# A change to a kernel

A Trainium2 kernel in Tile for eight cores. Each change is traced through the code before it is run; then its result is given, and at the end why.

## The inputs

From the reference program:

~~~python
kernel_name = 'mk_xattn_seq_d2_seqx_r4_8c29da'
~~~

The reference program's inputs, by name, type and shape, before any split over the cores:

~~~text
x: bfloat16 [2, 512, 320]
ctx_768: bfloat16 [2, 1024, 192]
L0_xattn_w_q: bfloat16 [320, 320]
L0_xattn_w_k: bfloat16 [192, 320]
L0_xattn_w_v: bfloat16 [192, 320]
L0_xattn_w_k_dis: bfloat16 [192, 320]
L0_xattn_w_v_dis: bfloat16 [192, 320]
L0_xattn_w_out: bfloat16 [320, 320]
L0_xattn_b_out: bfloat16 [320]
L1_xattn_Wq: bfloat16 [320, 320]
L1_xattn_Wk: bfloat16 [192, 320]
L1_xattn_Wv: bfloat16 [192, 320]
L1_xattn_Wo: bfloat16 [320, 320]
L1_xattn_bo: bfloat16 [320]
~~~

## The kernel

This version passes the check below.

~~~python
import contextlib
import concourse.bass as bass
from concourse import mybir
from concourse.kernels.custom_comms.operand import get_peer_info
from concourse.libnrt import PhysicalAddress, logical_to_physical_core_id
BF = mybir.dt.bfloat16
F32 = mybir.dt.float32
ALU = mybir.AluOpType
ACT = mybir.ActivationFunctionType
ET = mybir.EngineType
PS = bass.MemoryType.PSUM
EC = [(0, 112), (112, 112), (224, 96)]
SHIFT = 48.0
LOW, HIGH = 1e-33, 1e29
def input_shard_spec():
    return {
        "x": ("core_a", ("core_b", "hbm"), None),
        "ctx_768": ("core_a", None, None),
    }
def kernel(tc, ins, outs):
    nc = tc.nc
    out = outs[0]
    x, ctx = ins["x"], ins["ctx_768"]
    ctx0 = ctx[0, :, :]
    with (
        tc.tile_pool(name="const", bufs=1) as cp,
        tc.tile_pool(name="work", bufs=1) as wp,
        tc.tile_pool(name="pt", bufs=15) as ptp,
        tc.manual_schedule(),
        contextlib.ExitStack() as stack,
        contextlib.ExitStack() as kv_done,
    ):
        x_sb = cp.tile([128, 320], BF, name="x_sb")
        tok = cp.tile([128, 192], BF, name="tok")
        wq0 = cp.tile([112, 3, 320], BF, name="wq0")
        wkd = cp.tile([96, 2, 320], BF, name="wkd")
        wk0 = cp.tile([96, 2, 320], BF, name="wk0")
        wvd = cp.tile([96, 2, 320], BF, name="wvd")
        wv0 = cp.tile([96, 2, 320], BF, name="wv0")
        wout = cp.tile([80, 4, 320], BF, name="wout")
        ctx_sb = cp.tile([128, 2, 192], BF, name="ctx_sb")
        wk1 = cp.tile([96, 2, 384], BF, name="wk1")
        wq1 = cp.tile([112, 3, 384], BF, name="wq1")
        wv1 = cp.tile([96, 2, 320], BF, name="wv1")
        wo = cp.tile([128, 3, 320], BF, name="wo")
        b0 = cp.tile([128, 320], BF, name="b0")
        sel1 = cp.tile([128, 128], BF, name="sel1")
        sel0 = cp.tile([128, 128], BF, name="sel0")
        k_sl = [cp.tile([128, 3, 256], BF, name=f"k{d}") for d in range(4)]
        v_sl = [cp.tile([128, 2, 20, 17], BF, name=f"v{d}") for d in range(4)]
        every = cp.tile([128, 8, 320], BF, name="every")
        kbd = cp.tile([120, 3, 4, 48], BF, name="kbd")
        vbd = cp.tile([80, 4, 2, 48], BF, name="vbd")
        def rows(eng, t, w):
            eng.dma_start(out=t[:, 0:2, 0:320], in_=w[0:224, :].rearrange("(c p) e -> p c e", p=112))
            eng.dma_start(out=t[0:96, 2, 0:320], in_=w[224:320, :])
        def dcs(eng, t, w):
            eng.dma_start(out=t[:, :, 0:320], in_=w[:, :].rearrange("(c p) e -> p c e", p=96))
        zero = cp.tile([128, 512], BF, name="zero")
        ones = cp.tile([128, 512], BF, name="ones")
        ot = cp.tile([128, 3, 128], BF, name="ot")
        eps = cp.tile([128, 512], BF, name="eps")
        tot = cp.tile([128, 4], BF, name="tot")
        ident = cp.tile([128, 128], BF, name="ident")
        nc.vector.memset(zero[:], 0.0)
        nc.vector.memset(tok[64:128, :], 0.0)
        nc.vector.memset(tok[32:64, :], 0.0)
        nc.vector.memset(b0[:], 0.0)
        nc.scalar.preload_act_table_set("natural_log_exp_and_others")
        quarter = nc.scalar.partition_id() % 4
        nc.sync.dma_start(out=x_sb[:], in_=x[0, :, :])
        nc.gpsimd.dma_start(out=tok[0:32, :], in_=ctx0[0:32, :])
        nc.gpsimd.dma_start(out=tok[32:48, :], in_=ctx0[1008:1024, :])
        nc.gpsimd.memset(ident[:], 1.0)
        nc.gpsimd.affine_select(out=ident[:], in_=ident[:], compare_op=ALU.is_equal, fill=0.0, base=0,
                                pattern=[[-1, 128]], channel_multiplier=1)
        rows(nc.sync, wq0, ins["L0_xattn_w_q"])
        dcs(nc.sync, wkd, ins["L0_xattn_w_k_dis"])
        dcs(nc.sync, wk0, ins["L0_xattn_w_k"])
        dcs(nc.sync, wvd, ins["L0_xattn_w_v_dis"])
        dcs(nc.sync, wv0, ins["L0_xattn_w_v"])
        nc.sync.dma_start(out=wout[:], in_=ins["L0_xattn_w_out"][:, :].rearrange("(c p) e -> p c e", p=80))
        nc.vector.memset(ones[:], 1.0)
        mq = cp.tile([128, 8], F32, name="mq")
        nc.gpsimd.memset(mq[:], 1.0)
        nc.gpsimd.affine_select(out=mq[:], in_=mq[:], compare_op=ALU.is_ge, fill=0.0, base=0,
                                pattern=[[-16, 8]], channel_multiplier=1)
        nc.gpsimd.affine_select(out=mq[:], in_=mq[:], compare_op=ALU.is_ge, fill=0.0, base=15,
                                pattern=[[16, 8]], channel_multiplier=-1)
        mqp = cp.tile([128, 2], F32, name="mqp")
        m3 = cp.tile([120, 3], F32, name="m3")
        nc.gpsimd.memset(m3[:], 1.0)
        nc.gpsimd.affine_select(out=m3[:], in_=m3[:], compare_op=ALU.is_ge, fill=0.0, base=0,
                                pattern=[[-40, 3]], channel_multiplier=1)
        nc.gpsimd.affine_select(out=m3[:], in_=m3[:], compare_op=ALU.is_ge, fill=0.0, base=39,
                                pattern=[[40, 3]], channel_multiplier=-1)
        b16 = cp.tile([96, 6], BF, name="b16")
        nc.gpsimd.memset(b16[:], 2.0)
        nc.gpsimd.memset(b16[:, 2:3], 1.0)
        nc.gpsimd.memset(b16[:, 5:6], 1.0)
        nc.gpsimd.affine_select(out=b16[:], in_=b16[:], compare_op=ALU.is_ge, fill=0.0, base=0,
                                pattern=[[-16, 6]], channel_multiplier=1)
        nc.gpsimd.affine_select(out=b16[:], in_=b16[:], compare_op=ALU.is_ge, fill=0.0, base=15,
                                pattern=[[16, 6]], channel_multiplier=-1)
        nc.vector.memset(vbd[:, 2:4, :, :], 0.0)
        nc.vector.memset(ot[64:128, 0, :], 0.0)
        nc.vector.memset(ctx_sb[:, 0, 0:1], 0.0)
        nc.vector.memset(wo[64:128, 0, :], 0.0)
        nc.gpsimd.memset(eps[:].bitcast(F32), 0.0)
        nc.gpsimd.memset(eps[0:1, 0:340].rearrange("p (h d) -> p h d", d=17)[:, :, 16:17], 1e-36)
        nc.vector.memset(sel0[:], 0.0)
        nc.vector.memset(sel0[0:1, :], 1.0)
        nc.gpsimd.affine_select(out=sel1[:], in_=ones[:, 0:128], compare_op=ALU.is_equal, fill=0.0, base=-1,
                                pattern=[[0, 128]], channel_multiplier=1)
        nc.vector.memset(kbd[:, 0, 3, :], 0.0)
        nc.vector.memset(kbd[:, 1, 0, :], 0.0)
        nc.vector.memset(wk1[:, :, 320:384], 0.0)
        nc.vector.memset(wq1[:, :, 320:384], 0.0)
        nc.vector.memset(v_sl[0][:, :, :, 16:17], 1.0)
        nc.scalar.dma_start(out=ctx_sb[:], in_=ctx0[bass.ds(quarter * 256, 256), :].rearrange("(p b) c -> p b c", b=2))
        nc.sync.dma_start(out=b0[0:1, :], in_=ins["L0_xattn_b_out"][:].unsqueeze(0))
        nc.sync.dma_start(out=b0[1:2, :], in_=ins["L1_xattn_bo"][:].unsqueeze(0))
        dcs(nc.sync, wk1, ins["L1_xattn_Wk"])
        rows(nc.sync, wq1, ins["L1_xattn_Wq"])
        dcs(nc.sync, wv1, ins["L1_xattn_Wv"])
        def open_exchange():
            nonlocal kv
            nc.gpsimd.memset(every[:].rearrange("p r e -> p (r e)").bitcast(F32), 0.0)
            kv = kv_done.enter_context(tc.collective(
                replica_groups=[list(range(8))], sems=8,
                shared_outs=[t[:] for d in (1, 2, 3) for t in (k_sl[d], v_sl[d])] + [every[:]]))
            w1o = ins["L1_xattn_Wo"]
            nc.sync.dma_start(out=wo[0:64, 0, :], in_=w1o[0:64, :])
            for c, p0, p1 in ((1, 0, 64), (1, 64, 128), (2, 0, 64), (2, 64, 96), (2, 96, 128)):
                nc.sync.dma_start(out=wo[p0:p1, c, :], in_=w1o[128 * c - 64 + p0:128 * c - 64 + p1, :])
        kv = None
        xt = wp.tile([112, 3, 128], BF, name="xt")
        tokT = wp.tile([96, 2, 3, 16], BF, name="tokT")
        qt = wp.tile([120, 3, 128], BF, name="qt")
        e0t = wp.tile([96, 4, 128], BF, name="e0t")
        r0 = wp.tile([128, 4, 6], BF, name="r0")
        r16 = wp.tile([128, 4, 6, 16], BF, name="r16")
        p0 = wp.tile([96, 4, 128], BF, name="p0")
        vw = wp.tile([96, 4, 320], BF, name="vw")
        ctxT = wp.tile([96, 2, 256], BF, name="ctxT")
        x1t = wp.tile([112, 3, 128], BF, name="x1t")
        qp = wp.tile([128, 3, 2, 2, 64], BF, name="qp")
        def q1_mm(ps, m, qs=slice(0, 128)):
            for j in (0, 2, 1):
                n = EC[j][1]
                nc.tensor.matmul(ps, lhsT=wq1[0:n, j, m * 128:(m + 1) * 128], rhs=x1t[0:n, j, qs],
                                 start=j == 0, stop=j == 1)
        psX = stack.enter_context(tc.tile_pool(name="psX", bufs=2, space=PS))
        def mbank(shape, dt=F32):
            return psX.tile(shape, dt, name="m", tag="m")
        with tc.tile_pool(name="psF", bufs=2, space=PS) as psF, tc.tile_pool(name="psG", bufs=4, space=PS) as psG:
            def fbank(shape, dt=F32):
                return psF.tile(shape, dt, name="f", tag="f")
            def bank(shape, dt=F32):
                return psG.tile(shape, dt, name="g", tag="g")
            junk = mbank([128, 512])
            def warm(n, cols=512):
                for _ in range(n):
                    nc.tensor.matmul(junk[:, 0:cols], lhsT=zero[:, 0:128], rhs=zero[:, 0:cols], start=True, stop=True)
            warm(4)
            warm(1, 48)
            for j, (e0, n) in enumerate(EC):
                xps = bank([112, 128], BF)
                nc.tensor.transpose(xps[0:n, :], x_sb[:, e0:e0 + n], ident[:])
                (nc.vector.tensor_copy if j == 1 else nc.scalar.copy)(xt[0:n, j, :], xps[0:n, :])
            nc.vector.reduce_sum(mqp[:], mq[:].rearrange("p (a k) -> p k a", k=2), axis=mybir.AxisListType.X)
            open_exchange()
            warm(3, 128)
            HC = [(0, 120), (120, 120), (240, 80)]
            qps = [fbank([120, 2, 128]), fbank([80, 1, 128])]
            def q0_mm(j, ms):
                n = EC[j][1]
                for m in ms:
                    c0, w = HC[m]
                    nc.tensor.matmul(qps[m // 2][:, m % 2, :], lhsT=wq0[0:n, j, c0:c0 + w], rhs=xt[0:n, j, :],
                                     start=j == 0 and m != 1, stop=j == 2 and m != 0, skip_group_check=True)
            q0_mm(0, (0, 1))
            tps = bank([96, 2, 128], BF)
            for c in range(2):
                nc.tensor.transpose(tps[:, c, :], tok[:, c * 96:(c + 1) * 96], ident[:])
            nc.vector.tensor_copy(tokT[:], tps[:, :, 0:48].rearrange("p c (s t) -> p c s t", t=16))
            q0_mm(1, (0, 1))
            q0_mm(2, (0, 1))
            nc.scalar.copy(qt[:, 0:2, :], qps[0][:])
            DIS, ANAT = slice(0, 3, 2), slice(1, 2)
            def tok_mm(ps, w, c0, n, ts):
                for c in range(2):
                    nc.tensor.matmul(ps[:, ts, :], lhsT=w[:, c, c0:c0 + n], rhs=tokT[:, c, ts, :],
                                     start=c == 0, stop=c == 1)
            def spread(out, ps, n):
                rs = slice(0, 40 * n)
                k = out.shape[1]
                nc.vector.tensor_tensor(out, ps.rearrange("p m s t -> p m (s t)").unsqueeze(2).broadcast_to([40 * n, k, n, 48]),
                                        m3[rs, 0:n].unsqueeze(1).unsqueeze(3).broadcast_to([40 * n, k, n, 48]), op=ALU.mult)
            kps = [bank([w, 1, 3, 16]) for _, w in HC]
            def k0_chunk(m):
                c0, w = HC[m]
                tok_mm(kps[m][:, 0], wkd, c0, w, slice(0, 3))
                tok_mm(kps[m][:, 0], wk0, c0, w, ANAT)
                h0 = int(m == 1)
                spread(kbd[0:w, m:m + 1, h0:h0 + w // 40, :], kps[m][:], w // 40)
            k0_chunk(0)
            k0_chunk(1)
            for j in range(3):
                q0_mm(j, (2,))
            nc.scalar.copy(qt[0:80, 2, :], qps[1][:, 0, :])
            k0_chunk(2)
            del kps
            del qps
            PAIRS = [[(0, 0)], [(0, 2), (1, 0)], [(1, 2)], [(2, 0)]]
            def s0_mm(out, m, swap=False):
                for i, (c, b) in enumerate(PAIRS[m]):
                    w = HC[c][1]
                    k, q = kbd[0:w, c, b:b + 2, :].rearrange("p h t -> p (h t)"), qt[0:w, c, :]
                    if swap:
                        k, q = q, k
                    nc.tensor.matmul(out, lhsT=k, rhs=q, start=i == 0, stop=i == len(PAIRS[m]) - 1)
            def s0_half(hf):
                s = fbank([96, 2, 128])
                for i in range(2):
                    s0_mm(s[:, i, :], 2 * hf + i)
                nc.scalar.activation(e0t[:, 2 * hf:2 * hf + 2, :], s[:], ACT.Exp, scale=float(40 ** -0.5))
            def l_half(hf):
                for i in range(2 * hf, 2 * hf + 2):
                    nc.tensor.matmul(lps[hf][:, i - 2 * hf, :], lhsT=e0t[:, i, :], rhs=b16[:], start=True, stop=True)
            def recip(hf):
                ms = slice(2 * hf, 2 * hf + 2)
                with nc.allow_low_precision("bf16 softmax normaliser"):
                    nc.vector.reciprocal(r0[:, ms, :], lps.pop(hf)[:])
            def r_half(hf):
                ms = slice(2 * hf, 2 * hf + 2)
                nc.vector.tensor_copy(r16[:, ms, :, :], r0[:, ms, :].unsqueeze(3).broadcast_to([128, 2, 6, 16]))
            def v0_mm(ps, w, ms, ts):
                for i, m in enumerate(ms):
                    tok_mm(ps[:, i], w, m * 80, 80, ts)
            vps = [bank([80, 2, 3, 16]) for _ in range(2)]
            def v0_half(hf):
                ms = (2 * hf, 2 * hf + 1)
                v0_mm(vps[hf], wvd, ms, DIS)
                v0_mm(vps[hf], wv0, ms, ANAT)
            v0_half(0)
            s0_half(0)
            s0_half(1)
            spread(vbd[:, 0:2, :, :], vps[0][:], 2)
            v0_half(1)
            lps = {0: bank([128, 2, 6])}
            cps = [mbank([96, 2, 128], BF) for _ in range(2)]
            def ctx_copy(c):
                nc.scalar.copy(ctxT[:, c, :], cps.pop(0)[:].rearrange("p b k -> p (b k)"))
            for c in range(2):
                for b in range(2):
                    nc.tensor.transpose(cps[c][:, b, :], ctx_sb[:, b, c * 96:(c + 1) * 96], ident[:])
            ctx_copy(0)
            def k1_chunks(ms, bank=bank):
                ps = bank([128, len(ms), 256])
                for i, m in enumerate(ms):
                    for c in range(2):
                        nc.tensor.matmul(ps[:, i, :], lhsT=wk1[:, c, m * 128:(m + 1) * 128], rhs=ctxT[:, c, :],
                                         start=c == 0, stop=c == 1)
                return lambda: nc.scalar.copy(k_sl[0][:, ms[0]:ms[0] + len(ms), :], ps[:])
            def vw_block(m):
                ps = bank([96, 320])
                nc.tensor.matmul(ps[:], lhsT=vbd[:, m, :, :], rhs=wout[:, m, :], start=True, stop=True)
                nc.scalar.copy(vw[:, m, :], ps[:])
            def x1_mm(lhs, rhs, first=False, last=False, js=(0, 2, 1)):
                for j in js:
                    e0, n = EC[j]
                    nc.tensor.matmul(x1ps[j][0:n, :], lhsT=lhs(e0, n), rhs=rhs, start=first, stop=last,
                                     skip_group_check=True)
            def rb_half(hf, rb):
                for i in range(2):
                    nc.tensor.matmul(rb[:, i, :], lhsT=r16[:, 2 * hf + i, :, :], rhs=ident[:], start=True, stop=True)
                for i in range(2):
                    nc.vector.tensor_tensor(p0[:, 2 * hf + i, :], e0t[:, 2 * hf + i, :], rb[:, i, :], op=ALU.mult)
            l_half(0)
            vw_block(0)
            recip(0)
            spread(vbd[:, 2:4, :, :], vps[1][:], 2)
            r_half(0)
            del vps
            lps[1] = fbank([128, 2, 6])
            l_half(1)
            vw_block(1)
            recip(1)
            r_half(1)
            vw_block(2)
            vw_block(3)
            ctx_copy(1)
            x1ps = [fbank([112, 128]) for _ in range(2)]
            def x1_start(js):
                x1_mm(lambda e0, n: x_sb[:, e0:e0 + n], ident[:], first=True, js=js)
                x1_mm(lambda e0, n: b0[:, e0:e0 + n], sel0[:], js=js)
            x1_start((0,))
            rb_half(0, bank([96, 2, 128]))
            rb_half(1, mbank([96, 2, 128]))
            x1_start((1,))
            x1ps.append(bank([112, 128]))
            x1_start((2,))
            for m in range(4):
                x1_mm(lambda e0, n: vw[:, m, e0:e0 + n], p0[:, m, :], last=m == 3)
            for h in range(2):
                qs = slice(64 * h, 64 * h + 64)
                nc.vector.tensor_copy(x1t[:, 0, qs], x1ps[0][:, qs])
                nc.scalar.copy(x1t[0:96, 2, qs], x1ps[2][0:96, qs])
                nc.vector.tensor_copy(x1t[:, 1, qs], x1ps[1][:, qs])
            k1_chunks((0,))()
            k1_chunks((1,))()
            def q_out(ps, m, hs):
                n = hs.stop - hs.start
                nc.vector.tensor_tensor(
                    qp[:, m, hs, :, :].rearrange("p h a q -> p a h q"),
                    ps.rearrange("p (h q) -> p h q", h=n).unsqueeze(1).broadcast_to([128, 2, n, 64]),
                    mqp[:].unsqueeze(2).unsqueeze(3).broadcast_to([128, 2, n, 64]), op=ALU.mult)
            q1 = [mbank([128, 64]) for _ in range(2)]
            q1_mm(q1[0][:], 0, slice(0, 64))
            k1_chunks((2,))()
            q1_mm(q1[1][:], 0, slice(64, 128))
            q_out(q1[0][:], 0, slice(0, 1))
            q_out(q1[1][:], 0, slice(1, 2))
            q1.clear()
            def q_chunk(m):
                q1.append(mbank([128, 128]))
                q1_mm(q1[0][:], m)
            def q_copy(m):
                q_out(q1.pop()[:], m, slice(0, 2))
        def pa_of(arm, r):
            root = arm.logical - arm.logical % 8
            return PhysicalAddress.from_phys(
                logical_to_physical_core_id(root + r, arm.node_id_4, trn_type="TRN2"), node_id=arm.node_id_4)
        def send(cc, arm, r, dst, src, sem):
            peer = get_peer_info(arm.pa, pa_of(arm, r))
            cc.remote_dma(dst, src, remote_sem=sem, pid=peer.peer_pid, routing_id=peer.peer_routing_id,
                          dma_engine_mask=peer.peer_dma_mask)
        def arrivals(arm, src, dst):
            return bin(get_peer_info(pa_of(arm, src), pa_of(arm, dst)).peer_dma_mask).count("1")
        def exchange(i):
            sl = (k_sl, v_sl)[i]
            inc = set()
            for arm in tc.SwitchCoreId([ET.Pool], n=128):
                rank = arm.logical % 8
                for d in (1, 2, 3):
                    to = rank // 4 * 4 + (rank + d) % 4
                    send(kv, arm, to, sl[d][:], sl[0][:], kv.sems[3 * i + d - 1])
                    inc.add(arrivals(arm, rank, to))
            (inc,) = inc
            for d in (1, 2, 3):
                kv.wait_inc(kv.sems[3 * i + d - 1], inc, acquire=[sl[d][:]])
        exchange(0)
        flag = wp.tile([1, 2], mybir.dt.int32, name="flag")
        def count_safe(c, recip):
            parts, n = recip.shape
            safe = wp.tile([128, n], F32, name=f"safe{c}")
            nc.vector.tensor_scalar(safe[0:parts, :], recip, LOW, None, op0=ALU.is_ge)
            def second():
                with nc.allow_low_precision("a count up to 256"):
                    nc.vector.scalar_tensor_tensor(out=safe[0:parts, :], in0=recip, scalar=HIGH, in1=safe[0:parts, :],
                                                   op0=ALU.is_le, op1=ALU.mult, accum_out=tot[0:parts, c:c + 1])
            return second
        with tc.tile_pool(name="psS", bufs=2, space=PS, reuse_waits="tile") as psS:
            def v1_block(b):
                ps = mbank([128, 320])
                for c in range(2):
                    nc.tensor.matmul(ps[:], lhsT=ctxT[:, c, b * 128:(b + 1) * 128], rhs=wv1[:, c, :],
                                     start=c == 0, stop=c == 1)
                nc.vector.tensor_copy(v_sl[0][:, b, :, 0:16], ps[:].rearrange("p (h d) -> p h d", d=16))
            mine = wp.tile([128, 320], BF, name="mine")
            id2 = wp.tile([128, 64], BF, name="id2")
            nc.vector.tensor_tensor(id2[:], ident[:, 0:64], ident[:, 64:128], op=ALU.add)
            def rows_of(h):
                return slice(64 * h, 64 * h + 64)
            o, banks_o, fins = {}, [], []
            A, B, B2 = 0, 1, 2
            SPLIT = 208
            def fin_mm(i, lhs, w, cols=(0, 320), last=False):
                if i:
                    cols = (SPLIT, 320)
                nc.tensor.matmul(fins[i][:, 0:cols[1] - cols[0]], lhsT=lhs, rhs=w[:, cols[0]:cols[1]], start=False,
                                 stop=last, skip_group_check=True)
            def residual(part):
                lhs, w = ([(ident[:], x_sb), (ones[:, 0:128], b0)] + [(p0[:, m, :], vw[:, m, :]) for m in range(4)])[part]
                fin_mm(1, lhs, w)
            def residual_x1():
                fin_mm(0, sel1[:], b0)
                for j, (e0, n) in enumerate(EC):
                    nc.tensor.matmul(fins[0][:, e0:e0 + n], lhsT=x1t[0:n, j, :], rhs=ident[0:n, 0:n], start=False,
                                     stop=False, skip_group_check=True)
            def keep_warm(n, i=1):
                for _ in range(n):
                    nc.tensor.matmul(fins[i][:, 0:320 - SPLIT], lhsT=zero[:, 0:128], rhs=zero[:, 0:320 - SPLIT], start=False, stop=False,
                                     skip_group_check=True)
            def init_o(h, bank, n):
                nc.tensor.matmul(bank[:, 0:34 * n], lhsT=sel0[:], rhs=eps[:, 0:34 * n], start=True, stop=False,
                                 skip_group_check=True)
                o[h] = bank[:, 0:34 * n].rearrange("p (f a d) -> p f a d", a=2, d=17)
            def open_o():
                for h, n in ((A, 10), (B, 6)):
                    banks_o.append(mbank([128, 512]))
                    init_o(h, banks_o[h], n)
                fins.extend([banks_o[A][:, 136:456], banks_o[B][:, 204:204 + 320 - SPLIT]])
            halves = {h: {r: [(f, d, h) for f in range(r, 10, 4) for d in (1, 2, 3)] for r in range(4)} for h in (A, B)}
            def take(r, hs):
                q = [item for h in hs for item in halves[h][r]][:2]
                for item in q:
                    halves[item[2]][r].remove(item)
                return q
            banks = [[(f, 0, h)] for h in (A, B) for f in range(3)] + [[(f, 0, A), (f, 0, B)] for f in range(3, 10)]
            banks += [take(r, (A, B)) for r in (0, 2, 1, 3, 0, 1, 0, 2, 1, 3, 0, 2, 1, 3, 0, 1)]
            banks += [take(r, (B,)) for r in (2, 3, 0, 1, 0, 1, 2, 3, 0, 1, 2, 3, 0, 1)]
            sizes = [3] * 14 + [1]
            assert not any(q for h in halves.values() for q in h.values()) and len(banks) == sum(sizes)
            o_bf = wp.tile([128, 2, 10, 2, 16], BF, name="o_bf")
            nc.gpsimd.memset(ot[:].rearrange("p c q -> p (c q)").bitcast(F32), 0.0)
            nc.gpsimd.memset(o_bf[:].rearrange("p h f a d -> p (h f a d)").bitcast(F32), 0.0)
            rl = wp.tile([128, 2, 10], F32, name="rl")
            och = [(0, 64), (64, 128), (192, 128)]
            def flip(h, chs, ps, copy, first=False):
                for i, ch in enumerate(chs):
                    nc.tensor.matmul(ps[:, i, :], lhsT=o_bf[:, h, :, :, :].rearrange("p f a d -> p (f a d)")[
                        :, och[ch][0]:och[ch][0] + 128], rhs=id2[:], start=first, stop=True, skip_group_check=True)
                copy(ot[:, chs[0]:chs[-1] + 1, rows_of(h)], ps)
            def finish(ob, h, f0, n, c):
                fs = slice(f0, f0 + n)
                nc.vector.reciprocal(rl[:, h, fs], ob[:, :, 0, 16])
                for a in range(2):
                    rs = rows_of(a)
                    nc.vector.tensor_tensor(o_bf[rs, h, fs, a, :], ob[rs, :, a, 0:16],
                                            rl[rs, h, fs].unsqueeze(2).broadcast_to([64, n, 16]), op=ALU.mult)
                count_safe(c, rl[:, h, fs])()
            def add_counts(place, cols, first=False, last=False):
                for c in cols:
                    nc.tensor.matmul(place, lhsT=ones[:, 0:128], rhs=tot[:, c:c + 1], start=first and c == cols[0],
                                     stop=last and c == cols[-1], skip_group_check=True)
            def raise_flag(i, place):
                nc.vector.tensor_scalar(flag[:, i:i + 1], place[0:1, :], 128 * (34 + 10 * i) - 0.5, None, op0=ALU.is_lt)
            def pv(limit, hs):
                for h in hs:
                    for _ in range(min(limit, len(pend[h]))):
                        limit -= 1
                        f, d, p = pend[h].pop(0)
                        for b in range(2):
                            nc.tensor.matmul(o[h][:, f % 6 if h == B2 else f, :, :], lhsT=p[:, b, :],
                                             rhs=v_sl[d][:, b, 2 * f:2 * f + 2, :],
                                             start=False, stop=False, skip_group_check=True)
            def keep(items, p):
                for it, (f, d, h) in enumerate(items):
                    pend[B2 if h == B and f > 5 else h].append((f, d, p[:, it, :, :]))
            def a_flip():
                init_o(B2, banks_o[A], 4)
                residual_x1()
                flip(A, (0, 1, 2), banks_o[B][:, 316:508].rearrange("p (c q) -> p c q", q=64), nc.vector.tensor_copy)
            def a_out():
                for ch in range(3):
                    fin_mm(0, ot[:, ch, :], wo[:, ch, :], last=ch == 2)
                add_counts(banks_o[B][:, 508:509], (0, 1), last=True)
                raise_flag(0, banks_o[B][:, 508:509])
                nc.vector.tensor_copy(mine[rows_of(A), :], fins[0][0:64, :])
            def b_done():
                assert not pend[B]
                finish(o[B], B, 0, 6, 2)
            side = {0: [lambda: q_chunk(1), lambda: q_copy(1)], 1: [lambda: q_chunk(2)],
                    2: [lambda: q_copy(2), lambda: v1_block(0), lambda: v1_block(1), lambda: exchange(1)], 3: [open_o],
                    11: [lambda: finish(o[A], A, 0, 10, 1)], 12: [a_flip], 13: [a_out]}
            side.update({t: [lambda t=t: residual(t - 4)] for t in range(4, 10)})
            side[4].append(lambda: count_safe(0, r0[:].rearrange("p m g -> p (m g)"))())
            side[14] = [b_done]
            pend, late = {A: [], B: [], B2: []}, []
            pos = 0
            for t, n in enumerate(sizes):
                bs = banks[pos:pos + n]
                pos += n
                s = psS.tile([128, 3, 2, 2, 128], F32, name="s", tag="s")
                for it in range(2):
                    for b in range(2):
                        for i, items in enumerate(bs):
                            if it < len(items):
                                f, d, h = items[it]
                                rs = slice(32 * (f % 4), 32 * (f % 4) + 32)
                                nc.tensor.matmul(s[:, i, it, b, :], lhsT=k_sl[d][rs, f // 4, b * 128:(b + 1) * 128],
                                                 rhs=qp[rs, f // 4, h, :, :], start=True, stop=True,
                                                 tile_position=(32 * (f % 4), 0))
                p = ptp.tile([128, 3, 2, 2, 128], BF, name="p")
                its = len(bs[0])
                nc.scalar.activation(p[:, 0:n, 0:its, :, :], s[:, 0:n, 0:its, :, :], ACT.Exp, scale=0.25, bias=-SHIFT)
                if t > 3:
                    pv(7 if t < 13 else 9, (A, B) if t < 13 else (B, B2))
                for f in side.get(t, ()):
                    f()
                if 2 < t < 12:
                    keep_warm(4 if t < 11 else 2)
                for args in late:
                    keep(*args)
                late = [(items, p[:, i, :, :, :]) for i, items in enumerate(bs)]
            assert not pend[A]
            keep_warm(4, 0)
            pv(40, (B2,))
            ends = psS.tile([128, 3, 512], F32, name="ends", tag="s")
            flip(B, (0, 1), ends[:, 0, 0:128].rearrange("p (c q) -> p c q", q=64), nc.scalar.copy, first=True)
            for args in late:
                keep(*args)
            pv(4, (B2,))
            finish(o[B2], B, 6, 4, 3)
            add_counts(ends[:, 2, 0:1], (0, 1, 2), first=True)
            last = psS.tile([128, 3, 512], F32, name="last", tag="s")
            flip(B, (2,), last[:, 0, 0:64].unsqueeze(1), nc.scalar.copy, first=True)
            fin_mm(0, ot[:, 0, :], wo[:, 0, :], (0, SPLIT))
            add_counts(ends[:, 2, 0:1], (3,), last=True)
            raise_flag(1, ends[:, 2, 0:1])
            fin_mm(0, ot[:, 1, :], wo[:, 1, :], (0, SPLIT))
            for ch in range(2):
                fin_mm(1, ot[:, ch, :], wo[:, ch, :])
            for i in range(2):
                fin_mm(i, ot[:, 2, :], wo[:, 2, :], (0, SPLIT), last=True)
            nc.scalar.copy(mine[64:128, 0:SPLIT], fins[0][64:128, 0:SPLIT])
            nc.vector.tensor_copy(mine[64:128, SPLIT:320], fins[1][64:128, :])
        fixed = wp.tile([128, 320], BF, name="fixed")
        def flag_on(i, *engines):
            return nc.values_load(flag[:, i:i + 1], engines=engines, min_val=0, max_val=1,
                                  skip_runtime_bounds_check_because="it is the result of a comparison")
        with (
            tc.If(flag_on(1, ET.PE, ET.Activation, ET.DVE) != 0),
            tc.tile_pool(name="safe", bufs=1) as sp,
            tc.tile_pool(name="psA", bufs=1, space=PS) as psA,
            tc.tile_pool(name="psB", bufs=2, space=PS) as psB,
        ):
            def tmp(shape, dt=F32):
                return psB.tile(shape, dt, name="b", tag="b")
            sc = tmp([128, 24, 16])
            for m in range(4):
                s0_mm(sc[:, 6 * m:6 * m + 6, :].rearrange("p g t -> p (g t)"), m, swap=True)
            m0 = sp.tile([128, 24], F32, name="m0")
            e0 = sp.tile([128, 24, 16], F32, name="e0")
            pq = sp.tile([128, 24, 16], BF, name="pq")
            gate = sp.tile([128, 8, 3], F32, name="gate")
            nc.vector.memset(gate[:], 0.5)
            nc.vector.memset(gate[:, :, 2:3], 1.0)
            nc.vector.reduce_max(m0[:], sc[:], axis=mybir.AxisListType.X)
            nc.vector.tensor_tensor(e0[:], sc[:], m0[:].unsqueeze(2).broadcast_to([128, 24, 16]), op=ALU.subtract)
            nc.scalar.activation(e0[:], e0[:], ACT.Exp, scale=float(40 ** -0.5))
            nc.vector.reduce_sum(m0[:], e0[:], axis=mybir.AxisListType.X)
            nc.vector.reciprocal(m0[:], m0[:])
            nc.vector.tensor_tensor(m0[:], m0[:], gate[:].rearrange("p h g -> p (h g)"), op=ALU.mult)
            nc.vector.tensor_tensor(pq[:], e0[:], m0[:].unsqueeze(2).broadcast_to([128, 24, 16]), op=ALU.mult)
            p0s = sp.tile([96, 4, 128], BF, name="p0s")
            for m in range(4):
                t = tmp([96, 128], BF)
                nc.tensor.transpose(t[:], pq[:, 6 * m:6 * m + 6, :].rearrange("p g t -> p (g t)"), ident[:])
                nc.vector.tensor_copy(p0s[:, m, :], t[:])
            x1s = sp.tile([112, 3, 128], BF, name="x1s")
            for j, (c0, n) in enumerate(EC):
                t = tmp([112, 128])
                nc.tensor.matmul(t[0:n, :], lhsT=x_sb[:, c0:c0 + n], rhs=ident[:], start=True, stop=False)
                nc.tensor.matmul(t[0:n, :], lhsT=b0[:, c0:c0 + n], rhs=sel0[:], start=False, stop=False)
                for m in range(4):
                    nc.tensor.matmul(t[0:n, :], lhsT=vw[:, m, c0:c0 + n], rhs=p0s[:, m, :], start=False, stop=m == 3)
                nc.vector.tensor_copy(x1s[0:n, j, :], t[0:n, :])
            qs = sp.tile([128, 8, 128], BF, name="qs")
            pr = sp.tile([128, 8, 128], BF, name="pr")
            prT = sp.tile([128, 8, 128], BF, name="prT")
            top = sp.tile([128, 1], F32, name="top")
            os = sp.tile([128, 20, 16], BF, name="os")
            ots = sp.tile([128, 3, 128], BF, name="ots")
            nc.vector.memset(ots[64:128, 0, :], 0.0)
            o = psA.tile([128, 20, 17], F32, name="o")
            for h in range(20):
                if h % 8 == 0:
                    q = tmp([128, 128])
                    for j, (c0, n) in enumerate(EC):
                        nc.tensor.matmul(q[:], lhsT=wq1[0:n, j, h * 16:h * 16 + 128], rhs=x1s[0:n, j, :],
                                         start=j == 0, stop=j == 2)
                    nc.vector.tensor_tensor(qs[:], q[:].unsqueeze(1).broadcast_to([128, 8, 128]),
                                            mq[:].unsqueeze(2).broadcast_to([128, 8, 128]), op=ALU.mult)
                sc = psA.tile([128, 4, 256], F32, name="sc")
                for d in range(4):
                    nc.tensor.matmul(sc[:, d, :], lhsT=qs[:, h % 8, :], rhs=k_sl[d][:, h // 8, :], start=True, stop=True)
                nc.vector.reduce_max(top[:], sc[:].rearrange("p d k -> p (d k)"), axis=mybir.AxisListType.X)
                nc.vector.tensor_scalar(top[:], top[:], -0.25, None, op0=ALU.mult)
                nc.scalar.activation(pr[:].rearrange("p b k -> p (b k)"), sc[:].rearrange("p d k -> p (d k)"), ACT.Exp,
                                     scale=0.25, bias=top[:])
                t = tmp([128, 8, 128], BF)
                for b in range(8):
                    nc.tensor.transpose(t[:, b, :], pr[:, b, :], ident[:])
                nc.vector.tensor_copy(prT[:], t[:])
                for b in range(8):
                    nc.tensor.matmul(o[:, h, :], lhsT=prT[:, b, :], rhs=v_sl[b // 2][:, b % 2, h, :],
                                     start=h == 0 and b == 0, stop=b == 7, skip_group_check=True)
            rs = sp.tile([128, 20], F32, name="rs")
            nc.vector.reciprocal(rs[:], o[:, :, 16])
            nc.vector.tensor_tensor(os[:], o[:, :, 0:16], rs[:].unsqueeze(2).broadcast_to([128, 20, 16]), op=ALU.mult)
            for ch, (c0, n) in enumerate(och):
                t = tmp([128, 128], BF)
                nc.tensor.transpose(t[0:n, :], os[:].rearrange("p h d -> p (h d)")[:, c0:c0 + n], ident[:])
                nc.vector.tensor_copy(ots[0:n, ch, :], t[0:n, :])
            y = tmp([128, 320])
            nc.tensor.matmul(y[:], lhsT=ident[:], rhs=x_sb[:], start=True, stop=False)
            nc.tensor.matmul(y[:], lhsT=ones[:, 0:128], rhs=b0[:], start=False, stop=False)
            for m in range(4):
                nc.tensor.matmul(y[:], lhsT=p0s[:, m, :], rhs=vw[:, m, :], start=False, stop=False)
            for ch in range(3):
                nc.tensor.matmul(y[:], lhsT=ots[:, ch, :], rhs=wo[:, ch, :], start=False, stop=ch == 2)
            nc.vector.tensor_copy(fixed[:], y[:])
        out_v = out.rearrange("b (r p) e -> p (b r) e", p=128)
        for h in (A, B):
            rs = rows_of(h)
            for arm in tc.SwitchCoreId([ET.Pool], n=128):
                rank = arm.logical % 8
                with tc.If(flag_on(h, ET.Pool) != 0):
                    nc.gpsimd.tensor_copy(mine[rs, :], fixed[rs, :])
                if rank == 0:
                    kv.wait_inc(kv.sems[6 + h], sum(arrivals(arm, r, 0) for r in range(1, 8)), acquire=[every[rs, :, :]])
                else:
                    send(kv, arm, 0, every[rs, rank, :], mine[rs, :], kv.sems[6 + h])
            nc.sync.dma_start(out=out_v[rs, 0, :], in_=mine[rs, :])
            if h == A:
                nc.sync.dma_start(out=out_v[rs, 1:8, :], in_=every[rs, 1:8, :])
        kv_done.close()
        nc.scalar.dma_start(out=out_v[64:128, 1:8, :], in_=every[64:128, 1:8, :])
~~~

## The check

Each version is built for the chip and then run in the instruction-level simulator with its race detector on. The run must end, and the outputs must be finite and agree with the reference within bounds. A version can fail by a data race, a semaphore race, a deadlock, NaN or inf, wrong values, a read of memory that it has not written, or a refusal by the build. The simulator fills memory that was never written with NaN and refuses most reads of bytes that still belong to an earlier tile. Tile gives a tile its slot at its first write; tiles of one tag take their slots in the order in which the code first writes them, while other ready work may be reordered; a deadlock over slots is found when the kernel is built.

## Change 1, to the kernel above

~~~diff
--- before.py
+++ after.py
@@ -243,19 +243,26 @@
                 ms = (2 * hf, 2 * hf + 1)
                 v0_mm(vps[hf], wvd, ms, DIS)
                 v0_mm(vps[hf], wv0, ms, ANAT)
+            cps = [mbank([96, 2, 128], BF) for _ in range(2)]
+            def ctx_turn(c):
+                for b in range(2):
+                    nc.tensor.transpose(cps[c][:, b, :], ctx_sb[:, b, c * 96:(c + 1) * 96], ident[:])
+            def ctx_copy(copy, c):
+                copy(ctxT[:, c, :], cps.pop(0)[:].rearrange("p b k -> p (b k)"))
+            s0_half(0)
             v0_half(0)
-            s0_half(0)
+            ctx_turn(0)
             s0_half(1)
             spread(vbd[:, 0:2, :, :], vps[0][:], 2)
             v0_half(1)
+            v1 = vps[1][:].rearrange("p m s t -> p m (s t)")
+            nc.scalar.copy(vbd[0:40, 2:4, 0, :], v1[0:40])
+            nc.scalar.mul(vbd[:, 2:4, 1, :], v1, m3[0:80, 1:2])
             lps = {0: bank([128, 2, 6])}
-            cps = [mbank([96, 2, 128], BF) for _ in range(2)]
-            def ctx_copy(c):
-                nc.scalar.copy(ctxT[:, c, :], cps.pop(0)[:].rearrange("p b k -> p (b k)"))
-            for c in range(2):
-                for b in range(2):
-                    nc.tensor.transpose(cps[c][:, b, :], ctx_sb[:, b, c * 96:(c + 1) * 96], ident[:])
-            ctx_copy(0)
+            l_half(0)
+            ctx_turn(1)
+            ctx_copy(nc.vector.tensor_copy, 0)
+            del vps
             def k1_chunks(ms, bank=bank):
                 ps = bank([128, len(ms), 256])
                 for i, m in enumerate(ms):
@@ -277,26 +284,25 @@
                     nc.tensor.matmul(rb[:, i, :], lhsT=r16[:, 2 * hf + i, :, :], rhs=ident[:], start=True, stop=True)
                 for i in range(2):
                     nc.vector.tensor_tensor(p0[:, 2 * hf + i, :], e0t[:, 2 * hf + i, :], rb[:, i, :], op=ALU.mult)
-            l_half(0)
             vw_block(0)
             recip(0)
-            spread(vbd[:, 2:4, :, :], vps[1][:], 2)
             r_half(0)
-            del vps
             lps[1] = fbank([128, 2, 6])
             l_half(1)
             vw_block(1)
             recip(1)
+            rb0 = bank([96, 2, 128])
             r_half(1)
+            rb_half(0, rb0)
             vw_block(2)
             vw_block(3)
-            ctx_copy(1)
+            ctx_copy(nc.scalar.copy, 1)
+            del rb0
             x1ps = [fbank([112, 128]) for _ in range(2)]
             def x1_start(js):
                 x1_mm(lambda e0, n: x_sb[:, e0:e0 + n], ident[:], first=True, js=js)
                 x1_mm(lambda e0, n: b0[:, e0:e0 + n], sel0[:], js=js)
             x1_start((0,))
-            rb_half(0, bank([96, 2, 128]))
             rb_half(1, mbank([96, 2, 128]))
             x1_start((1,))
             x1ps.append(bank([112, 128]))
@@ -309,7 +315,6 @@
                 nc.scalar.copy(x1t[0:96, 2, qs], x1ps[2][0:96, qs])
                 nc.vector.tensor_copy(x1t[:, 1, qs], x1ps[1][:, qs])
             k1_chunks((0,))()
-            k1_chunks((1,))()
             def q_out(ps, m, hs):
                 n = hs.stop - hs.start
                 nc.vector.tensor_tensor(
@@ -318,8 +323,9 @@
                     mqp[:].unsqueeze(2).unsqueeze(3).broadcast_to([128, 2, n, 64]), op=ALU.mult)
             q1 = [mbank([128, 64]) for _ in range(2)]
             q1_mm(q1[0][:], 0, slice(0, 64))
+            k1_chunks((1,))()
+            q1_mm(q1[1][:], 0, slice(64, 128))
             k1_chunks((2,))()
-            q1_mm(q1[1][:], 0, slice(64, 128))
             q_out(q1[0][:], 0, slice(0, 1))
             q_out(q1[1][:], 0, slice(1, 2))
             q1.clear()
~~~

### Trace

1. Hunks in order.
   - (a) `cps` (tag `m`) is created earlier. `ctx_turn(c)` holds the transposes, and `ctx_copy` takes the copying function. The order becomes `s0_half(0)`, `v0_half(0)`, `ctx_turn(0)`, `s0_half(1)`, spread, `v0_half(1)`.
   - (b) A ScalarE copy and a `nc.scalar.mul` fill `vbd[:, 2:4]` from `vps[1]`. `l_half(0)`, `ctx_turn(1)`, a VectorE `ctx_copy` and `del vps` follow.
   - (c) The old `l_half(0)`, the second `spread` and `del vps` go. `rb0` (tag `g`) is filled by `rb_half(0, rb0)` after `r_half(1)`, ahead of `vw_block(2)`.
   - (d) The old `rb_half(0, ...)` goes, and `ctx_copy(nc.scalar.copy, 1)` runs on ScalarE as before.
   - (e) The order becomes `k1_chunks((0,))`, q1 first half, `k1_chunks((1,))`, q1 second half, `k1_chunks((2,))`.

2. Names. Does each call follow its definition?
   - `s0_half` and `l_half` are defined before `v0_half`, hence before the moved calls. `lps = {0: bank(...)}` precedes `l_half(0)`.
   - `rb_half` is defined just above `vw_block(0)`, and its early call comes later.
   - `v0_half` closes over `vps`, but its last call precedes `del vps`. The AP `v1` is last used above that line as well.

3. Does `v1`, still bound after `del vps`, hold a `g` slot for ever? If Python references controlled release, the old code would already stick. `junk` stays referenced by `warm`, yet both `cps` tiles were written before either was popped, with `bufs=2` on tag `m`. Release therefore follows a tile's accesses, and the last access to `vps[1]` is the `nc.scalar.mul`.

4. Contents of `vbd[:, 2:4]`. The removed spread computed `ps[p,m,t] * m3[p,h]` over [80, 2, 2, 48].
   - For h=0 the mask is 1 on partitions 0..39. The new copy writes `vbd[0:40, 2:4, 0, :]`, shape [40, 2, 48], from `v1[0:40]`, the same shape.
   - Who writes partitions 40..79 of h=0? `nc.vector.memset(vbd[:, 2:4, :, :], 0.0)` near the top, and nothing else touches them. They hold 0, as the mask gave.
   - For h=1 the mul covers all 80 partitions with `m3[0:80, 1:2]`. The affine selects keep p − 40k ≥ 0 and 39 + 40k − p ≥ 0, so column 1 is 1 on 40..79 and 0 on 0..39. The result equals the old one.
   - So `vw_block(2)` and `vw_block(3)` read fully written bytes with the old values.

5. Is the mul legal? The Trainium skill's ScalarE page says that scale may be a per-partition [128,1] pointer operand, that multiplication runs on this engine, and that copy sits in every table set. `m3` is F32 in SBUF, input is PSUM and output is bf16 SBUF. All start at partition 0. The printed lines do not show the builder method taking an AP for its factor, so a little doubt stays. The operation itself is within what the engine offers.

6. Ordering around that write. The memset is on VectorE, the new writes on ScalarE, the readers on TensorE. Every access is to a Tile tile and goes through its dependency tracking, which inserts the waits. `m3` was already read by earlier spreads after its GpSimd writes.

7. Slots of tag `m`, two of them: junk → 0, `cps[0]` → 1, `cps[1]` → 0, the tile of `rb_half(1)` → 1, `q1[0]` → 0, `q1[1]` → 1.
   - `ctx_turn(1)` needs junk finished, and its last write is `warm(3, 128)`.
   - `rb_half(1)` needs the VectorE copy of `cps[0]`, which is earlier in code.
   - `q1[0]` needs the ScalarE copy of `cps[1]`, also earlier. `q1[1]` needs the p0 products of half 1, also earlier.

   Index check: `ctx_turn(1)` uses `cps[1]` before any pop. `ctx_copy(..., 0)` then pops the first tile, and the later call with c=1 pops the remaining one into `ctxT[:, 1, :]`. That matches.

8. Slots of tag `g`, four of them, by first write, if they are taken in turn: xps 0,1,2 → 0,1,2; tps → 3; kps → 0,1,2; `vps[0]` → 3; `vps[1]` → 0; `lps[0]` → 1; vw0 → 2; vw1 → 3; rb0 → 0; vw2 → 1; vw3 → 2; `x1ps[2]` → 3; k1 chunks → 0,1,2.
   - vw1 needs the spread of `vps[0]`. rb0, if it takes the slot of `vps[1]`, needs its two ScalarE reads. vw2 needs `recip(0)`. All are earlier in code.
   - k1 chunk 0 needs the VectorE products of rb0; chunks 1 and 2 need the vw2 and vw3 copies. All are earlier.

   `rb0 = bank(...)` stands before `r_half(1)`, but its slot comes at the first write, which sits between vw1 and vw2, so creation order and write order agree.

9. Slots of tag `f`, two: `qps[0]`, `qps[1]`, s half 0, s half 1, `lps[1]`, `x1ps[0]`, `x1ps[1]`. Each predecessor's last reader (qt copies, Exp, Exp, `recip(1)`) is earlier in code. `s0_half(0)` coming before `v0_half(0)` does not alter that.

10. Could the queues form a circle across engines?
    - TensorE: scores 0, V half 0, turn 0, scores 1, V half 1, `l_half(0)` (needs Exp 0), turn 1, vw0 (needs the first spread), `l_half(1)` (needs Exp 1), vw1, `rb_half(0)` (needs `r_half(0)`), vw2 (needs the ScalarE fill).
    - ScalarE: Exp 0, Exp 1, copy, mul, vw0, vw1, vw2, vw3, ctx copy.
    - VectorE: spread, ctx copy 0, `recip(0)`, `r_half(0)`, `recip(1)`, `r_half(1)`, products.

    Every need points backward in code, so no circle arises.

11. PSUM flags. Does a `start=True` between two matmuls of an open group clear its bits? Groups inside `v0_half` and `l_half` stay contiguous within their own banks. The Trainium skill's PSUM page confines `first_mm` to the output's bank and quadrants. `rb0` has two single-matmul groups in disjoint columns, so nothing accumulates afterwards. x1 accumulation sits in three other banks.

12. The VectorE copy of a bf16 PSUM tile into `ctxT[:, 0, :]` is a read of any dtype, which the PSUM page allows. `k1_chunks` and `v1_block` read `ctxT` after both copies.

13. Last hunk. `q1_mm` writes `m` tiles and `k1_chunks` writes `g` tiles, so interleaving shares no bank. All three chunks of `k_sl[0]` are still written before `exchange(0)`, and both `q_out` calls still follow both q1 halves. No remote semaphore or count is touched.

14. Weighing. The riskiest new access is the partial ScalarE write of `vbd[0:40, 2:4, 0, :]`, which leaves partitions 40..79 to another writer. `nc.vector.memset(vbd[:, 2:4, :, :], 0.0)` closes it. The remaining doubt is the AP factor of `nc.scalar.mul`. Slots, values and ordering all hold, so the forecast is a pass.

Verdict before the run: it passes the check (chance of passing: 92 in 100).

### Result

The version passed the check.

## Why change 1 passed

A near version read memory that it had not written, or went out of bounds:

~~~text
concourse.bass_interp.WorkerFailure: Worker process crashed during simulation: 1 (exit code 1), 2 (exit code 1), 3 (exit code 1), 4 (exit code 1), 5 (exit code 1), 6 (exit code 1), 7 (exit code 1), 8 (exit code 1)
Worker 1 raised RuntimeError: Attempt to read data for sbuf tensor ctxT_202 (id: 51) accessed memory that's uninitialized
(The other workers' errors are in this exception's `raised`, and on stderr.)
~~~

From that version to this one:

~~~diff
--- before.py
+++ after.py
@@ -297,5 +297,5 @@
             vw_block(2)
             vw_block(3)
-            ctx_copy(nc.scalar.copy, 0)
+            ctx_copy(nc.scalar.copy, 1)
             del rb0
             x1ps = [fbank([112, 128]) for _ in range(2)]
~~~

The place that could most easily break is the split hand-over of `ctxT`. In `copy(ctxT[:, c, :], cps.pop(0)[:].rearrange("p b k -> p (b k)"))` the argument `c` picks only the destination. The source is whichever tile `cps.pop(0)` returns, so the two agree only if the calls run with c=0 and then c=1.

This version has `ctx_copy(nc.vector.tensor_copy, 0)` and, further down, `ctx_copy(nc.scalar.copy, 1)`. Both halves are therefore written, each from its own tile, before `k1_chunks((0,))()` runs.

The near version passes 0 in the second call. By the code, that puts the popped `cps[1]` over `ctxT[:, 0, :]`, and nothing writes `ctxT[:, 1, :]`. Its message names a read of sbuf tensor `ctxT_202` as uninitialised. It names no instruction; the likely reader is the c=1 matmul of `k1_chunks((0,))`, whose operand is `rhs=ctxT[:, c, :]`. The deciding rule, that never-written memory may as a rule not be read, comes from the check and the message.

The other new partial write, `nc.scalar.copy(vbd[0:40, 2:4, 0, :], v1[0:40])`, is completed by `nc.vector.memset(vbd[:, 2:4, :, :], 0.0)`, which supplies the zeros on partitions 40 to 79. What happens on the chip was not run.

The trace in hindsight. The forecast was right. Step 7 decided it: its index check follows both pops and finds that the later call "pops the remaining one into `ctxT[:, 1, :]`", and step 12 places the readers after both copies. Step 14 ranked the `vbd` write as riskier; step 4 closes that one with the memset. 

The result settles step 5's doubt: the build accepts `m3[0:80, 1:2]` as the factor of `nc.scalar.mul`, and the outputs agree within bounds. It is also consistent with the slot orders of steps 7 to 9: no deadlock was found, though a pass does not show which slot each tile took. Step 3 rested on inferring from the earlier passing code that release follows accesses, and step 5 on an unseen builder method.

To carry over. When a change splits a copy loop into separate calls whose argument picks the destination while a `pop(0)` picks the source, list the argument and the popped tile of each call, and check that every half is written before its first reader.
